# A change to a kernel

A Trainium2 kernel in raw Bass. Each change is traced through the code before it is run; then its result is given, and at the end why.

## The inputs

The reference program's inputs, by name, type and shape:

~~~text
x: float32 [64, 32, 256]
itok_B_1_198: int32 [64]
itok_B_0_7: int32 [64]
itok_B_0_6: int32 [64]
itok_B_0_15: int32 [64]
L0_cond_weights: float32 [200, 32, 32]
L0_attn_Wq: float32 [2048, 256]
L0_attn_Wk: float32 [2048, 256]
L0_attn_Wv: float32 [2048, 256]
L0_attn_Wg: float32 [2048, 256]
L0_attn_Wo: float32 [256, 2048]
L0_attn_Ws1: float32 [16, 256]
L0_attn_Ws2: float32 [1024, 16]
L0_attn_bs2: float32 [1024]
L0_attn_g_norm_weight: float32 [128]
L0_cond2_Wg: float32 [256, 1024]
L0_cond2_Wu: float32 [256, 1024]
L0_cond2_Wd: float32 [1024, 256]
L0_cond2_Ag: float32 [8, 256, 16]
L0_cond2_Bg: float32 [8, 16, 1024]
L0_cond2_Au: float32 [8, 256, 16]
L0_cond2_Bu: float32 [8, 16, 1024]
L0_cond2_Ad: float32 [8, 1024, 16]
L0_cond2_Bd: float32 [8, 16, 256]
L0_ffn_w1: float32 [682, 256]
L0_ffn_w3: float32 [682, 256]
L0_ffn_w2: float32 [256, 682]
L1_cond_W: float32 [256, 256]
L1_cond_A: float32 [8, 16, 256]
L1_cond_Bm: float32 [8, 256, 16]
L1_cond_scalings: float32 [8]
L1_attn_W_qkv: float32 [256, 768]
L1_attn_b_qkv: float32 [768]
L1_attn_W_dense: float32 [256, 256]
L1_attn_b_dense: float32 [256]
L1_cond2_W: float32 [16, 256, 256]
L1_cond2_b: float32 [16, 256]
L1_ffn_w_gate_up: float32 [1408, 256]
L1_ffn_w_down: float32 [256, 704]
~~~

## The kernel

This version passes the check below. Parts that the changes do not touch are left out, as marked.

~~~python
from contextlib import ExitStack
import concourse.bass as bass
from concourse import mybir
from concourse.bass import ds
F32 = mybir.dt.float32
F32R = mybir.dt.float32r
BF16 = mybir.dt.bfloat16
I32 = mybir.dt.int32
ALU = mybir.AluOpType
ACT = mybir.ActivationFunctionType
AX = mybir.AxisListType
P = 128
B, T, D = 64, 32, 256
BPG = P // T
G = B // BPG
KD = D // P
H0, DK, M0 = 16, 128, 64
HQ = 4
NQ = H0 // HQ
QW = HQ * DK
SW = HQ * M0
# ... lines 22 to 28 stand in the diff
def attention0(nc, k, xres, x, cond, wcond, w_slices, wo, ws1, ws2b, gnorm, rope_cos, rope_sin, maskA, mask01):
# ... lines 30 to 37 stand in the diff
        w_o = sb("w_o", [P, H0, D])
        w_s1 = sb("w_s1", [P, KD, RS])
        w_s2 = sb("w_s2", [RS + 1, H0 * M0])
        gn_col = sb("gn_col", [P, 1])
        cosb = sb("cosb", [P, QW])
        sinb = sb("sinb", [P, QW])
# ... lines 44 to 51 stand in the diff
        tq = [sb(f"tq{i}", [P, QW]) for i in range(2)]
        tk = [sb(f"tk{i}", [P, QW]) for i in range(2)]
        q_r = sb("q_r", [P, QW])
        k_r = sb("k_r", [P, QW])
# ... lines 56 to 61 stand in the diff
        es = sb("es", [P, SW])
        enz = sb("enz", [P, SW])
        esT_s = sb("esT_s", [P, SW])
        am = sb("am", [P, QW])
        ok = sb("ok", [P, SW])
        oksh = sb("oksh", [P, SW])
        ex = sb("ex", [P, SW])
        exz = sb("exz", [P, SW])
# ... lines 70 to 75 left out
        sq = sb("sq", [P, QW])
        ms = sb("ms", [P, HQ])
        mse = sb("mse", [P, HQ])
# ... lines 79 to 82 left out
        ogT_s = sb("ogT_s", [P, QW])
        PJ = [psum(f"PJ{i}", [P, QW]) for i in range(2)]
        TA = psum("TA", [P, QW])
        TB = psum("TB", [P, QW])
        AW = psum("AW", [P, QW])
        SC = psum("SC", [P, QW])
        OE = psum("OE", [P, QW])
        OO = psum("OO", [P, QW])
        def heads(ap, n=HQ):
            return ap.rearrange("p (h d) -> p h d", h=n)
        def halves(ap):
            return ap.rearrange("p (h s d) -> p h s d", h=HQ, s=2)
# ... lines 95 to 102 stand in the diff
        hsT_ev = sem("hsT_ev")
        uT_mm = sem("uT_mm")
# ... lines 105 to 111 stand in the diff
        early = sem("early")
        q_mm, k_mm, v_mm, g_mm = sem("q_mm"), sem("k_mm"), sem("v_mm"), sem("g_mm")
        s_mm, cum_mm = sem("s_mm"), sem("cum_mm")
        q_rot, k_rot = sem("q_rot"), sem("k_rot")
        q_add, k_add = sem("q_add"), sem("k_add")
# ... lines 117 to 119 left out
        s_clip, s_exp, z_rec = sem("s_clip"), sem("s_exp"), sem("z_rec")
        a_mm, a_mask = sem("a_mm"), sem("a_mask")
        ok_mm, ok_z, ok_max, ok_sub, ok_exp = [sem(n) for n in ("ok_mm", "ok_z", "ok_max", "ok_sub", "ok_exp")]
        p_sum, p_rec, p_z, p_norm = sem("p_sum"), sem("p_rec"), sem("p_z"), sem("p_norm")
        w2_mm, w2_mask = sem("w2_mm"), sem("w2_mask")
        o_mm, o_sq, o_ms, o_eps, o_rstd, o_gate, o_norm = [
            sem(n) for n in ("o_mm", "o_sq", "o_ms", "o_eps", "o_rstd", "o_gate", "o_norm")]
# ... lines 127 to 175 stand in the diff
            pool.wait_ge(ld, 16 * LOADS)
# ... lines 177 to 183 stand in the diff
                pool.wait_ge(q_rot, i + 1)
                pool.wait_ge(qT_tr, i)
                pool.tensor_tensor(q_r[:, :], tq[0][:, :], tq[1][:, :], ALU.add).then_inc(q_add, 1)
            def rotate_k(i):
                pool.wait_ge(k_rot, i + 1)
                pool.wait_ge(kT_tr, i)
                pool.tensor_tensor(k_r[:, :], tk[0][:, :], tk[1][:, :], ALU.add).then_inc(k_add, 1)
            def norm(i):
                pool.wait_ge(o_eps, i + 1)
                pool.tensor_tensor(rstd[:, :], mse[:, :], mhalf[:, :], ALU.pow).then_inc(o_rstd, 1)
                pool.wait_ge(o_rstd, i + 1)
                pool.wait_ge(o_gate, i + 1)
                pool.wait_ge(ogT_tr, i)
                pool.tensor_tensor(heads(og[:, :]), heads(og1[:, :]),
                                   rstd[:, :].unsqueeze(2).to_broadcast([P, HQ, DK]), ALU.mult).then_inc(o_norm, 1)
            def step(i, nxt, more):
                if nxt:
                    rotate_q(i + 1)
                pool.wait_ge(ok_exp, i + 1)
                pool.tensor_tensor(exz[:, :], ex[:, :], enz[:, :], ALU.mult).then_inc(p_z, 1)
                if nxt:
                    rotate_k(i + 1)
# ... lines 206 to 212 stand in the diff
            step(0, True, True)
            with pool.Fori(1, STEPS - LEAD) as i:
                step(i, True, True)
            with pool.Fori(STEPS - LEAD, STEPS - 1) as i:
                step(i, True, False)
# ... lines 218 to 239 stand in the diff
                    m = pe.matmul([TA, TB, AW, SC][n][0:RS, :], w_s1[:, c, :], hsT[:, c, n * 512:(n + 1) * 512],
                                  start=(c == 0), stop=(c == KD - 1))
                m.then_inc(uT_mm, 1)
            def project(i, n, bank, done):
                slot = i // G % 2
                terms = [(h, w, c) for c in range(KD) for h, w in ((hs_hi, w_hi), (hs_lo, w_hi), (hs_hi, w_lo))]
                for j, (h, w, c) in enumerate(terms):
                    m = pe.matmul(bank[:, :], h[:, c, :], w[:, slot, (c * 4 + n) * QW:(c * 4 + n + 1) * QW],
                                  start=(j == 0), stop=(j == len(terms) - 1))
                m.then_inc(done, 1)
# ... lines 250 to 255 stand in the diff
                pe.wait_ge(g_silu, i)
                project(i, 1, PJ[1], k_mm)
            def proj_v(i):
                pe.wait_ge(q_rot, i + 1)
# ... lines 260 to 266 stand in the diff
                project(i, 3, PJ[1], g_mm)
            def running(i):
                pe.wait_ge(s_exp, i + 1)
                pe.matmul(SC[:, SW:2 * SW], m01[:, 0:P], es[:, :], start=True, stop=True).then_inc(cum_mm, 1)
            def turn(bank, src, n, done):
                for h in range(n):
                    m = pe.transpose(bank[:, h * P:(h + 1) * P], src[:, h * P:(h + 1) * P], ident[:, :])
                m.then_inc(done, 1)
            def step(i, nxt, prev):
                pe.wait_ge(q_add, i + 1)
                pe.wait_ge(pT_ev, i)
                turn(TA, q_r, HQ, qT_tr)
# ... lines 279 to 291 stand in the diff
                    hp = slice(h * P, (h + 1) * P)
                    m = pe.matmul(AW[:, hp], kT_s[:, hp], qT_s[:, hp], start=True, stop=True)
                m.then_inc(a_mm, 1)
                if nxt:
                    proj_k(i + 1)
                if prev:
                    pe.wait_ge(o_norm, i)
                    turn(TB, og, HQ, ogT_tr)
                pe.wait_ge(a_mask, i + 1)
                pe.wait_ge(esT_ev, i + 1)
                for h in range(HQ):
                    m = pe.matmul(OE[:, h * M0:(h + 1) * M0], am[:, h * P:(h + 1) * P], es[:, h * M0:(h + 1) * M0],
# ... lines 304 to 319 stand in the diff
                for h in range(HQ):
                    rows, col = slice(h % 2 * M0, (h % 2 + 1) * M0), slice(h // 2 * P, (h // 2 + 1) * P)
                    m = pe.matmul([AW, TB][h % 2][:, col], esT_s[rows, col], pT_s[rows, col], start=True, stop=True)
                m.then_inc(w2_mm, 1)
                if nxt:
# ... lines 325 to 339 left out
            pe.wait_ge(ld, 16 * LOADS)
# ... lines 341 to 351 left out
            pe.wait_ge(o_norm, STEPS)
# ... lines 353 to 355 left out
        def _(act):
            def copy(out_, in_, ready, n, done):
                act.wait_ge(ready, n)
                act.activation(out_, in_, ACT.Copy).then_inc(done, 1)
            def v_out(i):
                copy(v_s[:, i % 2, :], PJ[0][:, :], v_mm, i + 1, v_ev)
            def s_e(i):
                act.wait_ge(s_clip, i + 1)
                act.activation(es[:, :], sclip[:, :], ACT.Exp).then_inc(s_exp, 1)
            def g_t(i):
# ... lines 366 to 378 stand in the diff
            def step(i, nxt, prev, more=False, far=True):
# ... lines 380 to 385 stand in the diff
                    split(i + LEAD)
                if prev:
                    copy(ogT_s[:, :], TB[:, :], ogT_tr, i, ogT_ev)
# ... lines 389 to 414 stand in the diff
            with act.Fori(STEPS - LEAD, STEPS - 2) as i:
                step(i, True, True)
            step(STEPS - 2, True, True, False, False)
            step(STEPS - 1, False, True)
# ... lines 419 to 457 stand in the diff
                                         op0=ALU.add, op1=ALU.mult).then_inc(g_silu, 1)
            def per_head(ap):
                return ap[:, :].unsqueeze(2).to_broadcast([P, HQ, M0])
            def y_out(i):
                dve.wait_ge(y_mm, i + 1)
                xr = xres[:, ds(i % G, 1), :].rearrange("p a d -> p (a d)")
                dve.tensor_tensor(xr, OE[:, 0:D], xr, ALU.add).then_inc(y_add, 1)
            def step(i, nxt, prev, far=True):
# ... lines 466 to 518 stand in the diff
            with dve.Fori(1, STEPS - 2) as i:
                step(i, True, True)
            step(STEPS - 2, True, True, False)
            step(STEPS - 1, False, True)
            y_out(STEPS - 1)
def mlp0(nc, k, xres, idx, wg, wu, wd, ag, au, ad, bg, bu, bd, w1, w3, w2):
    F = wg.shape[2]
    FC = F // P
    W = 512
# ... lines 528 to 535 left out
    with ExitStack() as ctx:
        sb, psum, sem = k.tools(ctx)
# ... lines 538 to 557 left out
        bank = [psum(f"m{i}", [P, W]) for i in range(8)]
# ... lines 559 to 564 left out
        h1_mm, h3_mm, f_tanh, f_t, f_h, f_dn = [sem("m0_" + n) for n in "h1_mm h3_mm f_tanh f_t f_h f_dn".split()]
        block = ctx.enter_context(nc.Block())
# ... lines 567 to 570 left out
        def _(sp):
            sp.dma_start(idx_i[:, :], idx.partition_broadcast(P)).then_inc(ld, 16)
            for to, of in loads:
                sp.dma_start(to if isinstance(to, bass.AP) else to[tuple([slice(None)] * len(of.shape))], of).then_inc(ld, 16)
        LD = 16 * (1 + len(loads))
        @block.gpsimd
        def _(pool):
            pool.memset(ones[:, :], 1.0).then_inc(ones_set, 1)
            pool.memset(sums[:, :], 0.0).then_inc(ones_set, 1)
        @block.tensor
        def _(pe):
            pe.wait_ge(ld, LD)
            pe.wait_ge(ones_set, 2)
            pe.wait_ge(tern_abs, 1)
            pe.matmul(bank[7][:, 0:4], ones[:, :], sums[:, :], start=True, stop=True).then_inc(tern_sum, 1)
            pe.wait_ge(tern_done, 1)
            with pe.Fori(0, NS) as i:
# ... lines 588 to 605 left out
                for m in range(FC):
                    cols = slice(m * P, (m + 1) * P)
                    if m >= 2:
                        pe.wait_ge(h_mul, i * FC + m - 1)
                    for n, (w, bb, u, done) in enumerate(((wg_s, bg_s, ugm, gate_mm), (wu_s, bu_s, uum, up_mm))):
                        for c in range(KD):
                            pe.matmul(bank[2 * n + m % 2][:, :], w[:, c, cols], xT[:, c, :], start=(c == 0), stop=False)
                        pe.matmul(bank[2 * n + m % 2][:, :], bb[:, cols], u[:, :], start=False, stop=True).then_inc(done, 1)
# ... lines 614 to 627 left out
                for m in range(HC):
                    cols = slice(m * P, m * P + hw[m])
                    if m >= 2:
                        pe.wait_ge(f_h, i * HC + m - 1)
                    for n, (w, done) in enumerate(((hi1, h1_mm), (hi3, h3_mm))):
# ... lines 633 to 635 left out
                        q.then_inc(done, 1)
# ... lines 637 to 640 left out
        def _(act):
            with act.Fori(0, NS) as i:
                act.wait_ge(x_copy, i + 1)
                act.wait_ge(xT_tr, i + 1)
                for c in range(KD):
                    m = act.activation(xT[:, c, :], bank[c][:, :], ACT.Copy)
                m.then_inc(xT_ev, 1)
                for m in range(FC):
                    act.wait_ge(gate_mm, i * FC + m + 1)
                    act.activation(th[:, m % 2, :], bank[m % 2][:, :], ACT.Tanh, scale=0.5).then_inc(tanh, 1)
                act.wait_ge(z_mm, i + 1)
                for c in range(KD):
                    act.activation(zT[:, c, :], bank[4 + c][:, :], ACT.Copy, scale=0.5).then_inc(z_ev, 1)
                for m in range(HC):
                    act.wait_ge(h1_mm, i * HC + m + 1)
                    act.activation(th[0:hw[m], m % 2, :], bank[m % 2][0:hw[m], :], ACT.Tanh,
                                   scale=scl[0:hw[m], 6:7]).then_inc(f_tanh, 1)
        @block.vector
        def _(dve):
            dve.wait_ge(ld, LD)
# ... lines 661 to 693 left out
            with dve.Fori(0, NS) as i:
                dve.tensor_copy(x_st[:, :, :], xres[:, ds(i * RG, RG), :]).then_inc(x_copy, 1)
                dve.wait_ge(u_mm, i + 1)
                dve.tensor_tensor(rows(ugm[:, :]), rows(bank[2][:, :]), spread(i), ALU.mult)
                dve.tensor_tensor(rows(uum[:, :]), rows(bank[3][:, :]), spread(i), ALU.mult).then_inc(u_mask, 1)
                for m in range(FC):
                    dve.wait_ge(tanh, i * FC + m + 1)
                    dve.scalar_tensor_tensor(out=t[:, m % 2, :], in0=th[:, m % 2, :], scalar=1.0, in1=bank[m % 2][:, :],
                                             op0=ALU.add, op1=ALU.mult).then_inc(t_mul, 1)
# ... lines 703 to 706 left out
                    dve.tensor_tensor(hT[:, m % 2, :], t[:, m % 2, :], bank[2 + m % 2][:, :], ALU.mult).then_inc(h_mul, 1)
                dve.wait_ge(dn_mm, (i + 1) * FC)
                dve.tensor_tensor(rows(adm[:, :]), rows(bank[6][:, :]), spread(i), ALU.mult).then_inc(ad_mask, 1)
                for m in range(HC):
                    s = slice(0, hw[m])
                    dve.wait_ge(f_tanh, i * HC + m + 1)
                    dve.scalar_tensor_tensor(out=t[s, m % 2, :], in0=th[s, m % 2, :], scalar=1.0, in1=bank[m % 2][s, :],
                                             op0=ALU.add, op1=ALU.mult).then_inc(f_t, 1)
# ... lines 715 to 718 left out
                    dve.tensor_tensor(hT[s, m % 2, :], t[s, m % 2, :], bank[2 + m % 2][s, :], ALU.mult).then_inc(f_h, 1)
# ... lines 720 to 725 left out
def attention1(nc, k, xres, idx, wc, aa, bm, scal, wqkv, bqkv, wden, bden, cneg, rcos, rsin):
    HD, NH = 16, 16
    NB4 = 4
    with ExitStack() as ctx:
        sb, psum, sem = k.tools(ctx)
# ... lines 731 to 760 left out
        block = ctx.enter_context(nc.Block())
        @block.sync
        def _(sp):
            sp.dma_start(idx_i[:, :], idx.partition_broadcast(P)).then_inc(ld, 16)
            sp.dma_start(bqkv_s[:, :], bqkv.partition_broadcast(P)).then_inc(ld, 16)
            sp.dma_start(bden_s[:, :], bden.unsqueeze(0)).then_inc(ld, 16)
            for to, of in loads:
                sp.dma_start(to[tuple([slice(None)] * len(of.shape))], of).then_inc(ld, 16)
        @block.gpsimd
        def _(pool):
            pool.memset(ones[:, :], 1.0).then_inc(ones_set, 1)
            pool.memset(qk[:, :, :], 0.0).then_inc(pads, 1)
            pool.memset(eT[:, :, :], 0.0).then_inc(pads, 1)
            pool.wait_ge(ld, LD)
            def front(g):
                pool.wait_ge(qk_add, g + 1)
                rot = qk[:, :, 0:4]
                swapped = rot.rearrange("p h (s d) -> p h s d", s=2)[:, :, ::-1, :]
                cos = rcos_s[:, :].unsqueeze(1).to_broadcast([P, 2 * NH, 4])
                sin = rsin_s[:, :].rearrange("p (s d) -> p s d", s=2).unsqueeze(1).to_broadcast([P, 2 * NH, 2, 2])
                pool.tensor_tensor(r1[:, :, :], rot, cos, ALU.mult).then_inc(r_cos, 1)
                pool.tensor_tensor(r2[:, :, :].rearrange("p h (s d) -> p h s d", s=2), swapped, sin, ALU.mult).then_inc(r_sin, 1)
                pool.wait_ge(r_cos, g + 1)
                pool.wait_ge(r_sin, g + 1)
                pool.tensor_tensor(rot, r1[:, :, :], r2[:, :, :], ALU.add).then_inc(r_sum, 1)
            with pool.Fori(0, G) as g:
                front(g)
        @block.tensor
        def _(pe):
            pe.wait_ge(ld, LD)
            pe.wait_ge(ones_set, 1)
            def front(g):
# ... lines 793 to 802 left out
                for oc in range(KD):
                    cols = slice(oc * P, (oc + 1) * P)
# ... lines 805 to 865 left out
        def _(act):
            def front(g):
                act.activation(x_st[:, :], xres[:, ds(g, 1), :].rearrange("p a d -> p (a d)"), ACT.Copy).then_inc(x_copy, 1)
                act.wait_ge(xT_tr, g + 1)
                act.activation(xT[:, :, :].rearrange("p c r -> p (c r)"), A[:, 0:D], ACT.Copy).then_inc(xT_ev, 1)
                act.wait_ge(c_mm, g + 1)
                act.activation(cT[:, :, :].rearrange("p c r -> p (c r)"), A[:, 0:D], ACT.Copy).then_inc(cT_ev, 1)
                for t_, bank, tr, ev in ((qT, QK, qT_tr, qT_ev), (kT, KT, kT_tr, kT_ev)):
                    act.wait_ge(tr, g + 1)
                    act.wait_ge(s_mm, g)
                    act.activation(t_[:, :, :].rearrange("p c r -> p (c r)"), bank[:, :], ACT.Copy).then_inc(ev, 1)
            def soft(g):
                act.wait_ge(s_sub, g + 1)
                act.activation(ex[:, :, :], sh[:, :, :], ACT.Exp, scale=HD ** -0.5).then_inc(s_exp, 1)
            def back(g):
                act.wait_ge(oT_tr, g + 1)
                act.activation(oT[:, :, :].rearrange("p c r -> p (c r)"), O[:, 0:D], ACT.Copy).then_inc(oT_ev, 1)
            front(0)
            with act.Fori(0, G - 1) as g:
                soft(g)
                front(g + 1)
                back(g)
            soft(G - 1)
            back(G - 1)
        @block.vector
        def _(dve):
# ... lines 892 to 897 left out
            def heads(ap):
                return ap.rearrange("p (h d) -> p h d", d=HD)
# ... lines 900 to 951 left out
def mlp1(nc, k, xres, out, idx, we, be, w1, w2):
# ... lines 953 to 960 left out
    with ExitStack() as ctx:
        sb, psum, sem = k.tools(ctx)
# ... lines 963 to 998 left out
        block = ctx.enter_context(nc.Block())
# ... lines 1000 to 1004 left out
        def _(sp):
            sp.dma_start(idx_i[:, :], idx.partition_broadcast(NE)).then_inc(ld, 16)
            for to, of in loads:
                sp.dma_start(to, of).then_inc(ld, 16)
            def store(i, e):
                sp.wait_ge(x_add, i * 2 + e + 1)
                sp.dma_start(out[ds((i * 2 + e) * P, P), :], xo[:, e, :]).then_inc(st2[e], 16)
            with sp.Fori(0, G // 2) as i:
                store(i, 0)
                store(i, 1)
            for e in range(2):
                sp.wait_ge(st2[e], 16 * (G // 2))
        @block.gpsimd
        def _(pool):
            pool.memset(ones[:, :], 1.0).then_inc(ones_set, 1)
            pool.memset(xTm[:, :, :, :], 0.0).then_inc(z_set, 1)
            pool.tensor_copy(idb[:, :], k.ident[:, :]).then_inc(ones_set, 1)
            pool.wait_ge(hot_set, 1)
            def stationary(g):
                pool.wait_ge(y_mm, g)
                pool.tensor_copy(hot_st[:, :, :], hot[:, ds(g * BPG, BPG)].unsqueeze(2).to_broadcast([NE, BPG, T])).then_inc(hot_copy, 1)
            stationary(0)
            with pool.Fori(1, G) as g:
                stationary(g)
        @block.tensor
        def _(pe):
            pe.wait_ge(ld, LD)
# ... lines 1032 to 1059 left out
            def gate_up(g):
# ... lines 1061 to 1066 left out
                for n in range(0, R1 * P, 512):
                    cols = slice(n, min(n + 512, R1 * P))
# ... lines 1069 to 1092 left out
        def _(act):
            act.wait_ge(wq_clip, 1)
            act.activation(w1q[:, :, :], w1_s[:, :, :], ACT.Copy, bias=-RND).then_inc(wq_int, 1)
            act.wait_ge(wq_clip, 2)
            act.activation(w2q[:, :, :], w2_s[:, :, :], ACT.Copy, bias=-RND).then_inc(wq_int, 1)
            for n, (src, dst, w) in enumerate(wT):
                act.wait_ge(wq_tr, n + 1)
                act.activation(dst, [YT, HT][n % 2][0:w, 0:P], ACT.Copy).then_inc(wq_ev, 1)
            act.wait_ge(z_set, 1)
            def front(g):
                act.wait_ge(xT_tr, g)
                act.activation(x_st[:, :], xres[:, ds(g, 1), :].rearrange("p a d -> p (a d)"), ACT.Copy).then_inc(x_copy, 1)
                act.wait_ge(xT_tr, g + 1)
                act.wait_ge(y_mm, g)
                for b in range(BPG):
                    cols = slice(b * T, (b + 1) * T)
                    m = act.activation(xTm[:, b, :, cols], XT[:, 0:D].rearrange("p (c r) -> p c r", c=KD)[:, :, cols], ACT.Copy)
                m.then_inc(xT_ev, 1)
            def mid(g):
                act.wait_ge(y_clip, g + 1)
                act.activation(yq[:, :], y_s[:, g % 2, :], ACT.Copy, bias=-RND).then_inc(y_int, 1)
                act.wait_ge(y_tr, g + 1)
                act.activation(yqT[:, :, :].rearrange("p c r -> p (c r)"), YT[:, 0:D], ACT.Copy).then_inc(yT_ev, 1)
            def hid(g):
                act.wait_ge(gu_ev, g + 1)
                act.wait_ge(sxh, g + 1)
                act.activation(th[:, :], gu[:, 0:I1], ACT.Tanh, scale=row[:, g % 2, 3:4]).then_inc(g_tanh, 1)
            def back(g):
                act.wait_ge(h_clip, g + 1)
                act.activation(hq[:, :], hr[:, :], ACT.Copy, bias=-RND).then_inc(h_int, 1)
                act.wait_ge(h_tr, g + 1)
                act.activation(hqT[:, 0:HC - 1, :].rearrange("p c r -> p (c r)"), HT[:, 0:(HC - 1) * P], ACT.Copy)
                act.activation(hqT[0:hw[-1], HC - 1, :], HT[0:hw[-1], (HC - 1) * P:HC * P], ACT.Copy).then_inc(hT_ev, 1)
            front(0)
            mid(0)
            hid(0)
            with act.Fori(0, G - 1) as g:
                front(g + 1)
                back(g)
                mid(g + 1)
                hid(g + 1)
            back(G - 1)
        @block.vector
        def _(dve):
            dve.wait_ge(ld, LD)
# ... lines 1138 to 1140 left out
            for n, (w, am, sc, rc, R) in enumerate(((w1_s, am1, sc1, rc1, R1), (w2_s, am2, sc2, rc2, R2))):
                wid = w.shape[2]
                dve.tensor_reduce(am[:, :], w[:, :, :], AX.X, ALU.max, apply_absolute_value=True).then_inc(wq_abs, 1)
# ... lines 1144 to 1146 left out
                dve.reciprocal(rc[:, :], sc[:, :]).then_inc(wq_rec, 1)
# ... lines 1148 to 1152 left out
                dve.tensor_scalar(w[:, :, :], w[:, :, :], RND, None, ALU.add).then_inc(wq_clip, 1)
# ... lines 1154 to 1163 left out
            def front(g):
# ... lines 1165 to 1167 left out
                dve.tensor_reduce(r[:, 0:1], Y[:, 0:D], AX.X, ALU.max, apply_absolute_value=True).then_inc(y_abs, 1)
# ... lines 1169 to 1171 left out
                dve.reciprocal(r[:, 2:3], r[:, 1:2]).then_inc(y_rec, 1)
# ... lines 1173 to 1176 left out
                dve.tensor_scalar(ys, ys, -QMAX, RND, ALU.max, ALU.add).then_inc(y_clip, 1)
# ... lines 1178 to 1182 left out
            def hid(g):
                r = row[:, g % 2, :]
                dve.wait_ge(g_tanh, g + 1)
                dve.scalar_tensor_tensor(out=hh[:, :], in0=th[:, :], scalar=1.0, in1=gu[:, 0:I1], op0=ALU.add, op1=ALU.mult).then_inc(g_t, 1)
# ... lines 1187 to 1189 left out
                dve.tensor_reduce(r[:, 5:6], hr[:, :], AX.X, ALU.max, apply_absolute_value=True).then_inc(h_abs, 1)
# ... lines 1191 to 1196 left out
                dve.reciprocal(r[:, 7:8], r[:, 6:7]).then_inc(h_rec, 1)
# ... lines 1198 to 1202 left out
                dve.tensor_scalar(hr[:, :], hr[:, :], -QMAX, RND, ALU.max, ALU.add).then_inc(h_clip, 1)
            def back(g, e, i):
# ... lines 1205 to 1210 left out
                dve.tensor_tensor(xo[:, e, :], xo[:, e, :], xr, ALU.add).then_inc(x_add, 1)
# ... lines 1212 to 1220 left out
            step(1, 1, 0)
            with dve.Fori(1, G // 2 - 1) as i:
                step(i * 2, 0, i)
                step(i * 2 + 1, 1, i)
            step(G - 2, 0, G // 2 - 1)
# ... lines 1226 to 1232 stand in the diff
            def sb(name, shape, dt=F32):
                return ctx.enter_context(nc.sbuf_tensor(name, shape, dt))
            def psum(name, shape, dt=F32):
                return ctx.enter_context(nc.psum_tensor(name, shape, dt))
            def sem(name):
                made.append(nc.alloc_semaphore(name=name))
                return made[-1]
# ... lines 1240 to 1242 left out
        sb, _, sem = tools(whole)
# ... lines 1244 to 1246 left out
        xres = sb("xres", [P, G, D])
        first = sem("first")
        with nc.Block() as block:
            @block.sync
            def _(sp):
                sp.dma_start(k.ident[:, :], a["identity"]).then_inc(first, 16)
# ... lines 1253 to 1274 stand in the diff
MLP1 = "expert we be w1i w2i".split()
def layout(i):
    import numpy as np
    def rows(a, n=P):
        return a.reshape(a.shape[0] // n, n, a.shape[1]).transpose(1, 0, 2)
    def ranks(a):
        return rows(a.transpose(1, 0, 2).reshape(a.shape[1], P))
    w = np.stack([rows(i["L0_attn_W" + c].T).reshape(P, KD, NQ, QW) for c in "qkvg"], 3)
# ... lines 1283 to 1305 left out
def constants():
# ... lines 1307 to 1317 left out
    return {
        "identity": np.eye(P, dtype=np.float32),
        "pcol": (np.arange(P) // 16).astype(np.float32).reshape(P, 1), "prow": np.arange(P, dtype=np.float32).reshape(P, 1),
        "rope_cos": np.tile(cos0, (1, HQ)), "rope_sin": np.tile(sin0, (1, HQ)),
# ... lines 1322 to 1338 left out
~~~

## The check

Each version is built for the chip and then run in the instruction-level simulator with its race detector on. The run must end, and the outputs must be finite and agree with the reference within bounds. A version can fail by a data race, a semaphore race, a deadlock, NaN or inf, wrong values, a read of memory that it has not written, or a refusal by the build. The simulator fills memory that was never written with NaN and refuses most reads of bytes that still belong to an earlier tile.

## Change 1, to the kernel above

~~~diff
--- before.py
+++ after.py
@@ -22,7 +22,8 @@
 RS = 16
 STEPS = NQ * G
 SLICE = KD * 4 * QW // G
-RING = 4
+RING = 2
+PARTS = 4
 LEAD = G + 1
 CLAMP = 32.0
 RMS_EPS = 1e-5
@@ -30,8 +31,10 @@
     with ExitStack() as ctx:
         sb, psum, sem = k.tools(ctx)
         ident = k.ident
+        PART = KD * 4 * QW // PARTS
         hsT = sb("hsT", [P, KD, G * P])
         uT = sb("uT", [RS + 1, G * P])
+        w_raw0 = [sb(f"w_raw0_{j}", [P, PART]) for j in range(PARTS - 1)]
         w_raw = sb("w_raw", [P, RING, SLICE])
         w_hi = sb("w_hi", [P, 2, KD * 4 * QW], F32R)
         w_lo = sb("w_lo", [P, 2, KD * 4 * QW], F32R)
@@ -44,8 +47,7 @@
         mA = sb("mA", [P, QW])
         m01 = sb("m01", [P, QW])
         idx = sb("idx", [1, B], I32)
-        xg = [sb(f"xg{i}", [P, D]) for i in range(2)]
-        bd = [sb(f"bd{i}", [P, P]) for i in range(2)]
+        bd = sb("bd", [P, G, P])
         hs_hi = sb("hs_hi", [P, KD, P], F32R)
         hs_lo = sb("hs_lo", [P, KD, P], F32R)
         u_st = sb("u_st", [RS + 1, P])
@@ -56,6 +58,7 @@
         qT_s = sb("qT_s", [P, QW])
         kT_s = sb("kT_s", [P, QW])
         v_s = sb("v_s", [P, 2, QW])
+        w_raw0.append(v_s[:, :, :].rearrange("p s n -> p (s n)"))
         th = sb("th", [P, QW])
         gs = sb("gs", [P, 2, QW])
         sclip = sb("sclip", [P, SW])
@@ -95,8 +98,8 @@
         def pairs(ap):
             return ap.rearrange("p (a e d) -> p a e d", a=HQ // 2, e=2)
         ld = sem("ld")
-        xg_in = [sem(f"xg_in{i}") for i in range(2)]
-        bd_in = [sem(f"bd_in{i}") for i in range(2)]
+        x_in = sem("x_in")
+        bd_in = [[sem(f"bd_in{q}_{j}") for j in range(PARTS)] for q in range(2)]
         bd_zero = sem("bd_zero")
         u_ones = sem("u_ones")
         hsT_mm = sem("hsT_mm")
@@ -105,7 +108,8 @@
         uT_ev = sem("uT_ev")
         consts = sem("consts")
         wo_scaled = sem("wo_scaled")
-        w_in = [sem(f"w_in{r}") for r in range(RING)]
+        w0_in = [sem(f"w0_in{j}") for j in range(PARTS)]
+        w_in = sem("w_in")
         hs_first, u_copied, hs_second = sem("hs_first"), sem("u_copied"), sem("hs_second")
         w_next = sem("w_next")
         w_first, w_second, w_lead = sem("w_first"), sem("w_second"), sem("w_lead")
@@ -127,49 +131,34 @@
         g_tanh, g_silu = sem("g_tanh"), sem("g_silu")
         y_mm, y_add = sem("y_mm"), sem("y_add")
         block = ctx.enter_context(nc.Block())
-        def load_xw(eng, i, e):
-            g = i * 2 + e
-            if not isinstance(i, int):
-                eng.wait_ge(hsT_mm, g - 1)
-            eng.dma_start(xg[e][:, :], x[ds(g * P, P), :]).then_inc(xg_in[e], 16)
-            for b in range(BPG):
-                w = eng.value_load(idx[0:1, ds(g * BPG + b, 1)], min_val=0, max_val=wcond.shape[0] - 1)
-                blk = bd[e][b * T:(b + 1) * T, b * T:(b + 1) * T]
-                eng.dma_start(blk, wcond[ds(w, 1), :, :].rearrange("a c d -> (a c) d")).then_inc(bd_in[e], 16)
-        LOADS = 8
+        def load_bd(eng, queue):
+            for j in range(PARTS):
+                with eng.Fori(j * G // PARTS, (j + 1) * G // PARTS) as g:
+                    for b in (2 * queue, 2 * queue + 1):
+                        w = eng.value_load(idx[0:1, ds(g * BPG + b, 1)], min_val=0, max_val=wcond.shape[0] - 1)
+                        blk = bd[b * T:(b + 1) * T, ds(g, 1), b * T:(b + 1) * T].rearrange("p a c -> p (a c)")
+                        eng.dma_start(blk, wcond[ds(w, 1), :, :].rearrange("a c d -> (a c) d")).then_inc(bd_in[queue][j], 16)
+        LOADS = 7
+        PART0 = slice(KD * 4 * QW - PART, KD * 4 * QW)
+        BD_ALL = 2 * G // PARTS * 16
         @block.sync
         def _(sp):
             sp.dma_start(idx[:, :], cond.unsqueeze(0)).then_inc(early, 16)
             sp.dma_start(w_s1[:, :, :], ws1).then_inc(early, 16)
+            sp.dma_start(xres[:, :, :], x.rearrange("(g p) d -> p g d", p=P)).then_inc(x_in, 16)
             sp.wait_ge(early, 32)
-            sp.wait_ge(bd_zero, 2)
-            load_xw(sp, 0, 0)
-            load_xw(sp, 0, 1)
-            with sp.Fori(1, G // 2) as i:
-                load_xw(sp, i, 0)
-                load_xw(sp, i, 1)
-            for to, of in ((w_s2, ws2b), (cosb, rope_cos), (sinb, rope_sin), (mA, maskA), (m01, mask01), (gn_col, gnorm)):
+            sp.wait_ge(bd_zero, 1)
+            load_bd(sp, 0)
+            for to, of in ((cosb, rope_cos), (sinb, rope_sin), (w_s2, ws2b), (mA, maskA), (m01, mask01), (gn_col, gnorm)):
                 sp.dma_start(to[:, :], of).then_inc(ld, 16)
             sp.dma_start(w_o[:, :, :], wo).then_inc(ld, 16)
-            sp.dma_start(xres[:, :, :], x.rearrange("(g p) d -> p g d", p=P)).then_inc(ld, 16)
-            for n in range(LEAD):
-                if n >= RING:
-                    sp.wait_ge(w_lead, n - RING + 1)
-                sp.dma_start(w_raw[:, n % RING, :], w_slices[n, :, :]).then_inc(w_in[n % RING], 16)
-            def load_slice(n, landed, split):
-                sp.wait_ge(w_next, landed)
-                sp.wait_ge(w_second, split)
+            sp.dma_start(w_raw[:, G % RING, :], w_slices[G, :, :]).then_inc(w_in, 16)
+            with sp.Fori(LEAD, STEPS) as n:
+                sp.wait_ge(w_second, n - G + 1)
                 sp.dma_start(w_raw[:, n % RING, :], w_slices[ds(n, 1), :, :].rearrange("a p n -> (a p) n")).then_inc(w_next, 16)
-            sp.wait_ge(w_lead, G - 1)
-            sp.wait_ge(w_second, 1)
-            sp.dma_start(w_raw[:, LEAD % RING, :], w_slices[LEAD, :, :]).then_inc(w_next, 16)
-            load_slice(LEAD + 1, 16, 1)
-            with sp.Fori(LEAD + 2, STEPS) as n:
-                load_slice(n, sp.snap((n - LEAD) * 16), sp.snap(n - RING - G + 2))
         @block.gpsimd
         def _(pool):
-            for i in range(2):
-                pool.memset(bd[i][:, :], 0.0).then_inc(bd_zero, 1)
+            pool.memset(bd[:, :, :], 0.0).then_inc(bd_zero, 1)
             pool.memset(uT[:, :], 1.0).then_inc(u_ones, 1)
             pool.memset(mhalf[:, :], -0.5).then_inc(consts, 1)
             pool.wait_ge(consts, 1)
@@ -177,7 +166,7 @@
             pool.tensor_scalar(w_o[:, :, :], w_o[:, :, :], gn_col[:, 0:1], 0.5, ALU.mult, ALU.mult).then_inc(wo_scaled, 1)
             def split(n):
                 slot, cols = n // G % 2, ds(n % G * SLICE, SLICE)
-                pool.wait_ge(w_first, n + 1)
+                pool.wait_ge(w_first, n - G + PARTS + 1)
                 pool.tensor_tensor(w_lo[:, slot, cols], w_raw[:, n % RING, :], w_hi[:, slot, cols].bitcast(F32),
                                    ALU.subtract).then_inc(w_second, 1)
             def rotate_q(i):
@@ -206,7 +195,9 @@
                 if more:
                     split(i + LEAD)
                 norm(i)
-            split(G - 1)
+            pool.wait_ge(w_first, PARTS)
+            pool.tensor_tensor(w_lo[:, 0, PART0], w_raw0[-1], w_hi[:, 0, PART0].bitcast(F32),
+                               ALU.subtract).then_inc(w_second, 1)
             split(G)
             rotate_q(0)
             rotate_k(0)
@@ -218,22 +209,18 @@
             step(STEPS - 1, False, False)
         @block.tensor
         def _(pe):
-            def hs_group(i, e):
-                g = i * 2 + e
-                pe.wait_ge(xg_in[e], 16 * (i + 1))
-                pe.wait_ge(bd_in[e], 64 * (i + 1))
-                if not isinstance(i, int):
-                    pe.wait_ge(hsT_ev, g - 1)
+            banks = (PJ[0], PJ[1], TA, TB, AW, SC, OE, OO)
+            pe.wait_ge(x_in, 16)
+            for g in range(G):
+                if g % (G // PARTS) == 0:
+                    pe.wait_ge(bd_in[0][g * PARTS // G], BD_ALL)
+                    pe.wait_ge(bd_in[1][g * PARTS // G], BD_ALL)
                 for c in range(KD):
-                    m = pe.matmul(PJ[e][:, c * P:(c + 1) * P], xg[e][:, c * P:(c + 1) * P], bd[e][:, :],
-                                  start=True, stop=True)
-                m.then_inc(hsT_mm, 1)
-            hs_group(0, 0)
-            hs_group(0, 1)
-            with pe.Fori(1, G // 2) as i:
-                hs_group(i, 0)
-                hs_group(i, 1)
-            pe.wait_ge(hsT_ev, G)
+                    m = pe.matmul(banks[g // 2][:, (g % 2 * KD + c) * P:(g % 2 * KD + c + 1) * P],
+                                  xres[:, g, c * P:(c + 1) * P], bd[:, g, :], start=True, stop=True)
+                if g % 2:
+                    m.then_inc(hsT_mm, 1)
+            pe.wait_ge(hsT_ev, G // 2)
             pe.wait_ge(early, 32)
             for n in range(4):
                 for c in range(KD):
@@ -250,6 +237,8 @@
             def proj_q(i):
                 pe.wait_ge(hs_second, i + 1)
                 pe.wait_ge(w_second, i // G * G + 1)
+                if isinstance(i, int) and i == 0:
+                    pe.wait_ge(w_lead, PARTS - 1)
                 pe.wait_ge(v_ev, i)
                 project(i, 0, PJ[0], q_mm)
             def proj_k(i):
@@ -260,7 +249,7 @@
                 project(i, 2, PJ[0], v_mm)
             def slots(i):
                 pe.wait_ge(u_copied, i + 1)
-                pe.wait_ge(z_rec, i)
+                pe.wait_ge(z_rec, i * 2)
                 pe.matmul(SC[:, 0:SW], u_st[:, :], w_s2[:, ds(i // G * SW, SW)], start=True, stop=True).then_inc(s_mm, 1)
             def proj_g(i):
                 pe.wait_ge(k_rot, i + 1)
@@ -279,13 +268,13 @@
                 pe.wait_ge(k_add, i + 1)
                 pe.wait_ge(w2_mask, i)
                 turn(TB, k_r, HQ, kT_tr)
-                if nxt:
-                    proj_q(i + 1)
                 pe.wait_ge(s_exp, i + 1)
                 pe.wait_ge(y_add, i - 1) if prev else None
                 for h in range(SW // P):
                     m = pe.transpose(OE[:, SW + h * P:SW + (h + 1) * P], es[:, h * P:(h + 1) * P], ident[:, :])
                 m.then_inc(esT_tr, 1)
+                if nxt:
+                    proj_q(i + 1)
                 pe.wait_ge(qT_ev, i + 1)
                 pe.wait_ge(kT_ev, i + 1)
                 for h in range(HQ):
@@ -304,16 +293,16 @@
                                   start=True, stop=True)
                 m.then_inc(ok_mm, 1)
                 if nxt:
+                    slots(i + 1)
                     proj_v(i + 1)
-                    slots(i + 1)
                 if prev:
                     heads_out(i - 1, i + 1)
-                if nxt:
-                    running(i + 1)
                 pe.wait_ge(p_norm, i + 1)
                 for h in range(SW // P):
                     m = pe.transpose(TA[:, h * P:(h + 1) * P], pr[:, h * P:(h + 1) * P], ident[:, :])
                 m.then_inc(pT_tr, 1)
+                if nxt:
+                    running(i + 1)
                 pe.wait_ge(pT_ev, i + 1)
                 pe.wait_ge(esT_ev, i + 1)
                 pe.wait_ge(ogT_ev, i)
@@ -366,13 +355,15 @@
                 act.wait_ge(g_mm, i + 1)
                 act.wait_ge(g_silu, i)
                 act.activation(th[:, :], PJ[1][:, :], ACT.Tanh, scale=0.5).then_inc(g_tanh, 1)
-            def stationaries(i):
-                g = i % G
+            def hs_high(i):
                 if not isinstance(i, int) or i > 0:
                     act.wait_ge(g_mm, i)
                     act.wait_ge(hs_second, i)
-                act.activation(hs_hi[:, :, :], hsT[:, :, ds(g * P, P)], ACT.Copy).then_inc(hs_first, 1)
-                act.activation(u_st[:, :], uT[:, ds(g * P, P)], ACT.Copy).then_inc(u_copied, 1)
+                act.activation(hs_hi[:, :, :], hsT[:, :, ds(i % G * P, P)], ACT.Copy).then_inc(hs_first, 1)
+            def u_copy(i):
+                if not isinstance(i, int) or i > 0:
+                    act.wait_ge(s_mm, i)
+                act.activation(u_st[:, :], uT[:, ds(i % G * P, P)], ACT.Copy).then_inc(u_copied, 1)
             def split(n):
                 slot, cols = n // G % 2, ds(n % G * SLICE, SLICE)
                 act.activation(w_hi[:, slot, cols], w_raw[:, n % RING, :], ACT.Copy).then_inc(w_first, 1)
@@ -380,6 +371,8 @@
                 copy(qT_s[:, :], TA[:, :], qT_tr, i + 1, qT_ev)
                 copy(kT_s[:, :], TB[:, :], kT_tr, i + 1, kT_ev)
                 copy(esT_s[:, :], OE[:, SW:2 * SW], esT_tr, i + 1, esT_ev)
+                if nxt:
+                    u_copy(i + 1)
                 if more:
                     act.wait_ge(g_mm, i + 1)
                     act.wait_ge(w_next, 16 * (i + 1))
@@ -389,26 +382,37 @@
                 act.wait_ge(ok_sub, i + 1)
                 act.activation(ex[:, :], oksh[:, :], ACT.Exp).then_inc(ok_exp, 1)
                 if nxt:
+                    s_e(i + 1)
                     v_out(i + 1)
-                    s_e(i + 1)
                 copy(pT_s[:, :], TA[:, 0:SW], pT_tr, i + 1, pT_ev)
+                if nxt and far:
+                    hs_high(i + 2)
                 if nxt:
                     g_t(i + 1)
-                    if far:
-                        stationaries(i + 2)
                 act.wait_ge(o_mm, i + 1)
                 act.wait_ge(o_ms, i) if prev else None
                 act.activation(sq[:, :], OO[:, :], ACT.Square).then_inc(o_sq, 1)
-            for n in range(LEAD):
-                act.wait_ge(w_in[n % RING], 16 * (n // RING + 1))
-                split(n)
-            act.wait_ge(hsT_ev, G)
+            for j in range(PARTS):
+                part = slice(j * G // PARTS, (j + 1) * G // PARTS)
+                act.dma_start(w_raw0[j][:, :].rearrange("p (g n) -> p g n", n=SLICE),
+                              w_slices[part, :, :].rearrange("g p n -> p g n")).then_inc(w0_in[j], 16)
+            act.wait_ge(early, 32)
+            act.wait_ge(bd_zero, 1)
+            load_bd(act, 1)
+            for j in range(PARTS):
+                act.wait_ge(w0_in[j], 16)
+                act.activation(w_hi[:, 0, j * PART:(j + 1) * PART], w_raw0[j][:, :],
+                               ACT.Copy).then_inc(w_first, 1)
+            act.wait_ge(hsT_ev, G // 2)
             act.wait_ge(uT_ev, 4)
-            stationaries(0)
+            hs_high(0)
+            u_copy(0)
+            act.wait_ge(w_in, 16)
+            split(G)
+            s_e(0)
             v_out(0)
-            s_e(0)
+            hs_high(1)
             g_t(0)
-            stationaries(1)
             step(0, True, False, True)
             with act.Fori(1, STEPS - LEAD) as i:
                 step(i, True, True, True)
@@ -419,39 +423,39 @@
             copy(ogT_s[:, :], TB[:, :], ogT_tr, STEPS, ogT_ev)
         @block.vector
         def _(dve):
-            def hs_out(i, e):
-                g = i * 2 + e
-                dve.wait_ge(hsT_mm, g + 1)
-                dve.tensor_copy(hsT[:, :, ds(g * P, P)], PJ[e][:, 0:D].rearrange("p (c r) -> p c r", c=KD)).then_inc(hsT_ev, 1)
-            with dve.Fori(0, G // 2) as i:
-                hs_out(i, 0)
-                hs_out(i, 1)
+            for n, bank in enumerate((PJ[0], PJ[1], TA, TB, AW, SC, OE, OO)):
+                dve.wait_ge(hsT_mm, n + 1)
+                dve.tensor_copy(hsT[:, :, 2 * n * P:(2 * n + 2) * P].rearrange("p c (g r) -> p g c r", g=2),
+                                bank[:, :].rearrange("p (g c r) -> p g c r", g=2, c=KD)).then_inc(hsT_ev, 1)
             dve.wait_ge(u_ones, 1)
             for n in range(4):
                 dve.wait_ge(uT_mm, n + 1)
                 dve.tensor_copy(uT[0:RS, n * 512:(n + 1) * 512], [TA, TB, AW, SC][n][0:RS, :]).then_inc(uT_ev, 1)
-            for n in range(G - 1):
-                dve.wait_ge(w_first, n + 1)
-                dve.tensor_tensor(w_lo[:, 0, n * SLICE:(n + 1) * SLICE], w_raw[:, n % RING, :],
-                                  w_hi[:, 0, n * SLICE:(n + 1) * SLICE].bitcast(F32), ALU.subtract).then_inc(w_lead, 1)
+            for j in range(PARTS - 1):
+                cols = slice(j * PART, (j + 1) * PART)
+                dve.wait_ge(w_first, j + 1)
+                dve.tensor_tensor(w_lo[:, 0, cols], w_raw0[j][:, :], w_hi[:, 0, cols].bitcast(F32),
+                                  ALU.subtract).then_inc(w_lead, 1)
             dve.wait_ge(ld, 16 * LOADS)
             def hs_rest(i):
                 dve.wait_ge(hs_first, i + 1)
                 dve.tensor_tensor(hs_lo[:, :, :], hsT[:, :, ds(i % G * P, P)], hs_hi[:, :, :].bitcast(F32),
                                   ALU.subtract).then_inc(hs_second, 1)
-            def rope(i, bank, ready, t, added, done):
+            def rope_cos_part(i, bank, ready, t, added):
                 dve.wait_ge(ready, i + 1)
                 if not isinstance(i, int) or i > 0:
                     dve.wait_ge(added, i)
                 dve.tensor_tensor(t[0][:, :], bank[:, :], cosb[:, :], ALU.mult)
+            def rope_sin_part(bank, t, done):
                 dve.tensor_tensor(halves(t[1][:, :]), halves(bank[:, :])[:, :, ::-1, :], halves(sinb[:, :]),
                                   ALU.mult).then_inc(done, 1)
             def clip(i):
                 dve.wait_ge(s_mm, i + 1)
                 dve.tensor_scalar(sclip[:, :], SC[:, 0:SW], CLAMP, -CLAMP, ALU.min, ALU.max).then_inc(s_clip, 1)
-            def z(i):
+            def z(i, half):
                 dve.wait_ge(cum_mm, i + 1)
-                dve.reciprocal(enz[:, :], SC[:, SW:2 * SW]).then_inc(z_rec, 1)
+                cols = slice(half * SW // 2, (half + 1) * SW // 2)
+                dve.reciprocal(enz[:, cols], SC[:, SW:2 * SW][:, cols]).then_inc(z_rec, 1)
             def silu(i):
                 dve.wait_ge(g_tanh, i + 1)
                 dve.scalar_tensor_tensor(out=gs[:, i % 2, :], in0=th[:, :], scalar=1.0, in1=PJ[1][:, :],
@@ -466,53 +470,60 @@
                 dve.wait_ge(a_mm, i + 1)
                 dve.tensor_tensor(am[:, :], AW[:, :], mA[:, :], ALU.mult).then_inc(a_mask, 1)
                 if nxt:
-                    rope(i + 1, PJ[0], q_mm, tq, q_add, q_rot)
+                    rope_cos_part(i + 1, PJ[0], q_mm, tq, q_add)
+                    rope_sin_part(PJ[0], tq, q_rot)
                 dve.wait_ge(ok_mm, i + 1)
-                dve.wait_ge(z_rec, i + 1)
+                dve.wait_ge(z_rec, 2 * i + 2)
                 dve.tensor_tensor(ok[:, :], OE[:, 0:SW], enz[:, :], ALU.mult).then_inc(ok_z, 1)
                 dve.wait_ge(ok_z, i + 1)
                 dve.tensor_reduce(mx[:, :], heads(ok[:, :]), AX.X, ALU.max).then_inc(ok_max, 1)
                 dve.wait_ge(ok_max, i + 1)
                 dve.tensor_tensor(heads(oksh[:, :]), heads(ok[:, :]), per_head(mx), ALU.subtract).then_inc(ok_sub, 1)
                 if nxt:
-                    rope(i + 1, PJ[1], k_mm, tk, k_add, k_rot)
+                    clip(i + 1)
+                    rope_cos_part(i + 1, PJ[1], k_mm, tk, k_add)
                 dve.wait_ge(ok_exp, i + 1)
                 dve.tensor_reduce(sm[:, :], heads(ex[:, :]), AX.X, ALU.add).then_inc(p_sum, 1)
-                if nxt:
-                    clip(i + 1)
                 dve.wait_ge(p_sum, i + 1)
                 dve.reciprocal(rsm[:, :], sm[:, :]).then_inc(p_rec, 1)
                 dve.wait_ge(p_rec, i + 1)
                 dve.wait_ge(p_z, i + 1)
                 dve.tensor_tensor(heads(pr[:, :]), heads(exz[:, :]), per_head(rsm), ALU.mult).then_inc(p_norm, 1)
+                if nxt:
+                    rope_sin_part(PJ[1], tk, k_rot)
                 if prev:
                     y_out(i - 1)
+                if nxt:
+                    z(i + 1, 0)
                 dve.wait_ge(w2_mm, i + 1)
                 for odd, bank in enumerate((AW, TB)):
                     m = dve.tensor_tensor(pairs(w2m[:, :])[:, :, odd, :], bank[:, 0:2 * P].rearrange("p (a d) -> p a d", a=2),
                                           pairs(m01[:, :])[:, :, odd, :], ALU.mult)
                 m.then_inc(w2_mask, 1)
                 if nxt:
-                    z(i + 1)
-                    if far:
-                        hs_rest(i + 2)
+                    z(i + 1, 1)
+                if nxt and far:
+                    hs_rest(i + 2)
                 dve.wait_ge(o_sq, i + 1)
+                dve.tensor_reduce(ms[:, :], heads(sq[:, :]), AX.X, ALU.add).then_inc(o_ms, 1)
+                dve.wait_ge(o_ms, i + 1)
+                if prev:
+                    dve.wait_ge(o_rstd, i)
+                dve.tensor_scalar(mse[:, :], ms[:, :], 1.0 / DK, RMS_EPS, ALU.mult, ALU.add).then_inc(o_eps, 1)
                 dve.wait_ge(g_silu, i + 1)
                 if prev:
                     dve.wait_ge(o_norm, i)
                 dve.tensor_tensor(og1[:, :], OO[:, :], gs[:, i % 2, :], ALU.mult).then_inc(o_gate, 1)
-                dve.tensor_reduce(ms[:, :], heads(sq[:, :]), AX.X, ALU.add).then_inc(o_ms, 1)
                 if nxt:
                     silu(i + 1)
-                dve.wait_ge(o_ms, i + 1)
-                if prev:
-                    dve.wait_ge(o_rstd, i)
-                dve.tensor_scalar(mse[:, :], ms[:, :], 1.0 / DK, RMS_EPS, ALU.mult, ALU.add).then_inc(o_eps, 1)
             hs_rest(0)
-            rope(0, PJ[0], q_mm, tq, q_add, q_rot)
-            rope(0, PJ[1], k_mm, tk, k_add, k_rot)
+            rope_cos_part(0, PJ[0], q_mm, tq, q_add)
+            rope_sin_part(PJ[0], tq, q_rot)
+            rope_cos_part(0, PJ[1], k_mm, tk, k_add)
+            rope_sin_part(PJ[1], tk, k_rot)
             clip(0)
-            z(0)
+            z(0, 0)
+            z(0, 1)
             hs_rest(1)
             silu(0)
             step(0, True, False)
@@ -1226,7 +1237,7 @@
             back(G - 1, 1, G // 2 - 1)
 class Kit:
     pass
-def build(nc, a, out, stages=('a0', 'm0', 'a1', 'm1')):
+def build(nc, a, out):
     with ExitStack() as whole:
         made = []
         def tools(ctx):
@@ -1253,22 +1264,12 @@
                 sp.dma_start(k.pcol[:, :], a["pcol"]).then_inc(first, 16)
                 sp.dma_start(k.prow[:, :], a["prow"]).then_inc(first, 16)
                 sp.wait_ge(first, 48)
-                if 'xin' in a:
-                    sp.dma_start(xres[:, :, :], a["xin"].rearrange("(g p) d -> p g d", p=P)).then_inc(first, 16)
-                    sp.wait_ge(first, 64)
-        if 'a0' in stages: attention0(nc, k, xres, *[a[n] for n in ATT0])
-        if 'm0' in stages: mlp0(nc, k, xres, *[a[n] for n in MLP0])
-        if 'a1' in stages: attention1(nc, k, xres, *[a[n] for n in ATT1])
+        attention0(nc, k, xres, *[a[n] for n in ATT0])
+        mlp0(nc, k, xres, *[a[n] for n in MLP0])
+        attention1(nc, k, xres, *[a[n] for n in ATT1])
         nc.clear_and_free_semaphores(made)
         nc.all_engine_barrier()
-        if 'm1' in stages: mlp1(nc, k, xres, out, *[a[n] for n in MLP1])
-        if 'm1' not in stages:
-            fin = sem("fin")
-            with nc.Block() as block:
-                @block.sync
-                def _(sp):
-                    sp.dma_start(out.rearrange("(g p) d -> p g d", p=P), xres[:, :, :]).then_inc(fin, 16)
-                    sp.wait_ge(fin, 16)
+        mlp1(nc, k, xres, out, *[a[n] for n in MLP1])
 ATT0 = "x cond wcond w_slices wo ws1 ws2b gnorm rope_cos rope_sin mask_scale mask01".split()
 MLP0 = "ada0 wg wu wd ag au ad bg bu bd w1 w3 w2".split()
 ATT1 = "ada1 wc aa bm scal wqkv1 bqkv1 wden bden cneg rcos1 rsin1".split()
~~~

### Trace

1. The diff, in order.
 - Constants: RING 4 to 2, PARTS=4.
 - Buffers: PART=1024; three new `w_raw0` tiles, with `v_s` as the fourth; `w_raw` halves; `xg` goes; `bd` becomes [P,16,P].
 - Semaphores: `x_in`, `bd_in[2][4]`, `w0_in[4]`, a single `w_in`.
 - SP: `xres` is loaded early, `load_bd` runs on SP and ACT, LOADS is 7, the slice loop is new.
 - Pool: one `bd` memset, a new wait in `split`, a `PART0` subtract.
 - PE: unrolled hs over eight banks; `w_lead` wait in `proj_q(0)`; `slots` waits `z_rec` at 2i; esT before `proj_q`; `slots` before `proj_v`; `running` after pT.
 - ACT: `stationaries` becomes `hs_high` and `u_copy`; reordered prologue and step.
 - DVE: hs copies, `w_lead` parts, split rope, `z` in halves, `clip` earlier, tail reordered.
 - `build` loses its stages.

2. Space, in bytes per partition. hsT 16384, uT 8192, w_raw0 12288, w_raw 2048, w_hi and w_lo 65536, w_o 16384, w_s1 128, w_s2 4096: 125056. gn_col (padded to 32), cosb, sinb, mA, m01 at 8192, idx 256, bd 8192, hs_hi and hs_lo 2048, u_st 512: 144288. tq and tk 8192, q_r/k_r/qT_s/kT_s 8192, v_s 4096, th 2048, gs 4096: 170912. Eight SW tiles 8192, am 2048, sq 2048, ogT_s 2048: 185248. Tiles whose declarations are left out are sized from use: pr, pT_s 2048, w2m 2048, og and og1 4096, about seven small ones 224: 193664. xres 16384, ident and prow at most 1024, pcol 32: at most 211104. The Trainium skill's SBUF page gives about 208 KiB usable, 212992. About 1.9 KB is left; it fits, subject to those unseen lines.

3. Hs phase: does every `bd` block land before use? Each (queue, j) loop covers 4 values of g with 2 DMAs each: 8 × 16 = 128, and BD_ALL = 2·16//4·16 = 128. PE waits for both queues at g = 0, 4, 8, 12. Each semaphore is waited on only at its full total, so partial completions do not matter. Zeroes come first through `bd_zero` at 1. `idx` is covered by `early` 32 on both issuing engines. `xres` is waited on through `x_in` 16.

4. Banks: g=0,1 fill PJ[0] columns 0:512, and only g odd increments. DVE waits `hsT_mm` n+1, so bank n is no longer being written. `(g c r)` matches column (g%2·2+c)·128. Eight `hsT_ev` equal G//2, and PE waits for all eight before TA, TB, AW, SC are reused for uT. No bank clash arises.

5. Is anything reading xres before it is loaded, or writing it too soon? The only other user in `attention0`, `y_out`, waits `y_mm`, which follows PE's `x_in` wait and all hs matmuls. Closed.

6. `v_s` as a landing buffer: the DMA fills it, ACT reads it (`w_first` 4), Pool subtracts it after `w_first` ≥ PARTS and raises `w_second` to 1. Can `v_out(0)` overwrite it early? `v_out(0)` needs `v_mm` 1; projection 0 needs `proj_q(0)`, whose `w_second` ≥ 1 follows Pool's read. The PE prologue order is left out, but v terms use `w_lo` too, and `proj_v` waits `q_rot`, hence `q_mm`. Closed.

7. Weight counts. `proj_q(0)` also needs `w_lead` 3, the other three parts. At i=16 it needs `w_second` 17: one part plus splits 16..31, exactly 17. At i=32, 33. Pool's `split(16)` waits `w_first` 5: four parts, then ACT's `split(G)`. For n=17, 6.

8. Ring of two. Slice 16 uses slot 0 through `w_in`. n=17 waits `w_second` 2 (slice 16 split) and uses slot 1; n=18 waits 3 and overwrites slot 0, whose reads by ACT and Pool are both over. Only one `w_next` DMA is in flight, so a wait of 16·(i+1) cannot be met by a later one. Last: i=46 reads n=63 with `w_next` 752, and 47 DMAs give 752. A cycle? ACT's split 17 needs the DMA, which needs Pool's `split(16)` in the prologue. No cycle. The w_hi overwrite at n=32 happens at i=15 after `g_mm` 16, the last use of slot 0.

9. `u_st`: `u_copy(i+1)` waits `s_mm` i+1, so `slots(i)` has read it; `slots(i+1)` waits `u_copied` i+2. ACT issues it before anything depending on `clip(i+1)`. Closed.

10. Bank SC. `slots(i+1)` waits `z_rec` 2i+2, both halves of `z(i)`. `clip(i+1)` reads, then `s_e(i+1)`, then `running(i+1)` behind `s_exp`; the two `z` halves read after `cum_mm` i+2. Between the halves PE writes AW and TB, not SC. The start flag in `slots` clears bits only, and the right half is not accumulated. Closed.

11. `enz` and `es`. `z(i+1,0)` is after DVE's waits on `p_z` i+1 and `ok_z`, so Pool and DVE have read the old enz. `ok` waits `z_rec` 2i+2, both halves. `s_e(i+1)` overwrites es after `ok_sub`, hence after `ok_mm`; the esT transposes and `running(i)` precede that on PE, whose matmuls complete in program order by the TensorE page.

12. Split rope: can PJ[1] or tk change between cosine and sine parts? `proj_g(i+1)` waits `k_rot` i+2, raised only by the sine part; `added` guards both tk tiles against Pool's earlier read. Pool's `rotate_k` sits after its `p_z`, and DVE's sine part after its `p_z` wait, so they do not lock.

13. Walk of a middle step for deadlock. PE: turns, esT (s_exp already raised in the previous step), `proj_q`, scores, `proj_k` (g_silu from the previous step), ok, `slots`, `proj_v`, heads, pT, `running`, w2. DVE: am, rope q, ok, `clip`, cosine k, sums, p_norm, sine, y, z half, w2 mask. ACT: qT, kT, esT, `u_copy`, ex, `s_e`, `v_out`, pT, `hs_high`, `g_t`. `z(i+1,0)` stands before DVE's w2 mask, but `running(i+1)` needs only p_norm and s_exp. `y_out(i-1)` needs heads_out, which PE issues before waiting on p_norm. `hs_high(i+2)` needs g_mm i+2, the same count the older `g_t(i+1)` needed, so no new dependence is added. Where `proj_g` stands is left out.

14. OE: esT at step i waits `y_add` i-1, and PE holds the ok matmuls until `esT_ev`. The earlier esT position therefore cannot meet ACT's copy or DVE's `y_out`.

15. Tail: `o_ms`, mse, og1 keep `o_sq`, `o_rstd`, `o_norm` waits, so ACT and DVE do not read OO together. Pool's `norm` waits both `o_eps` and `o_gate`. `hs_rest(i+2)` waits `hs_first`, which follows `g_mm`, so hs_lo is free.

16. Prologue: ACT `s_e(0)` needs `clip(0)`, after both ropes; `hs_high(1)` needs g_mm 1 and hs_second 1; DVE then does `hs_rest(1)` and `silu(0)`. `running(0)` needs only s_exp. No cycle in the printed lines, though the PE order is unseen. Final steps: far=False drops both `hs_high` and `hs_rest` at 62, and `u_copy(63)` still runs.

17. Weighing: no fault was found in the printed lines. The riskiest access is the weight load into `v_s`, closed by `proj_q(0)` waiting `w_second` 1; the tightest quantity is SBUF, with under 2 KB spare. The forecast is a pass.

Verdict before the run: it passes the check (chance of passing: 83 in 100).

### Result

The version passed the check.

## Why change 1 passed

A near version was refused by the build:

~~~text
AssertionError: ran out of SBUF while allocating tensor ogT_s (dt.float32[128, 512]); need 2048B, have 160B (base=229184, top=229344)
  line 1336, in kernel: build(nc, aps, out)
  line 1266, in build: attention0(nc, k, xres, *[a[n] for n in ATT0])
  line 84, in attention0: ogT_s = sb("ogT_s", [P, QW])
  line 1244, in sb: return ctx.enter_context(nc.sbuf_tensor(name, shape, dt))
~~~

From that version to this one (the hunks that bear on the fault; 4 others are left out):

~~~diff
--- before.py
+++ after.py
@@ -32,7 +32,8 @@
         sb, psum, sem = k.tools(ctx)
         ident = k.ident
+        PART = KD * 4 * QW // PARTS
         hsT = sb("hsT", [P, KD, G * P])
         uT = sb("uT", [RS + 1, G * P])
-        w_raw0 = sb("w_raw0", [P, KD * 4 * QW])
+        w_raw0 = [sb(f"w_raw0_{j}", [P, PART]) for j in range(PARTS - 1)]
         w_raw = sb("w_raw", [P, RING, SLICE])
         w_hi = sb("w_hi", [P, 2, KD * 4 * QW], F32R)
@@ -58,4 +59,5 @@
         kT_s = sb("kT_s", [P, QW])
         v_s = sb("v_s", [P, 2, QW])
+        w_raw0.append(v_s[:, :, :].rearrange("p s n -> p (s n)"))
         th = sb("th", [P, QW])
         gs = sb("gs", [P, 2, QW])
@@ -196,5 +197,5 @@
                 norm(i)
             pool.wait_ge(w_first, PARTS)
-            pool.tensor_tensor(w_lo[:, 0, PART0], w_raw0[:, PART0], w_hi[:, 0, PART0].bitcast(F32),
+            pool.tensor_tensor(w_lo[:, 0, PART0], w_raw0[-1], w_hi[:, 0, PART0].bitcast(F32),
                                ALU.subtract).then_inc(w_second, 1)
             split(G)
~~~

The change could most easily have broken on SBUF space. In the near version `w_raw0 = sb("w_raw0", [P, KD * 4 * QW])` takes 4096 fp32 values, 16384 B per partition. The message says `ogT_s` needed 2048 B and had 160, a shortfall of 1888.

This version allocates three tiles of `PART` = 1024 values, 12288 B, and uses `v_s` as the fourth landing buffer through `w_raw0.append(...)`. That frees 4096 B. At `ogT_s` 4256 B remain, and 2208 B after it. The deciding rule, that an allocation must fit below the allocator's top, comes from the message.

Sharing `v_s` brings a new hazard: `v_out(0)` could overwrite bytes that ACT and Pool still need. Pool's subtract of `w_raw0[-1]` waits `w_first` at `PARTS`, so ACT's four copies are done, and then raises `w_second`. `proj_q` waits `w_second` at 1. `proj_v(0)` waits `q_rot`, which follows `q_mm`, and `v_out(0)` waits `v_mm`. Pool's read therefore precedes the overwrite. No run of a version without that order is shown.

On a chip. No chip run of this version is shown, and a pass in the simulator leaves that open.

The trace in hindsight. The forecast was right. Step 2 decided space and step 6 the shared buffer.

Step 2 is false in "About 1.9 KB is left", and step 17 in "under 2 KB spare": the message gives 160 + 4096 − 2048 = 2208 B. The trace's 212992 − 211104 = 1888 included guessed sizes for tiles declared in left-out lines.

The skill's SBUF page gives about 208 KiB usable, while the message shows top=229344. Whether its base already holds the 16 KiB scratch is not printed.

Steps 6, 13 and 16 rested partly on left-out PE lines. The pass settles the doubts over space and the prologue cycle for the build and the simulator only.

To carry over. When a landing buffer is folded into a later tile to make a kernel fit, recount the bytes saved against the allocator's shortfall, and follow the semaphores from the last read of the landed data to the tile's first ordinary write.
